# A change to a kernel

A Trainium2 kernel in Tile. Each change is traced through the code before it is run; then its result is given, and at the end why.

## The kernel

This version passes the check below. Parts that the changes do not touch are left out, as marked.

~~~python
from collections import defaultdict
from contextlib import ExitStack
from functools import partial
from types import SimpleNamespace
import concourse.bass as bass
import concourse.tile as tile
from concourse import mybir
from concourse._compat import with_exitstack
F32 = mybir.dt.float32
AF = mybir.ActivationFunctionType
ALU = mybir.AluOpType
AX = mybir.AxisListType
PSUM = bass.MemoryType.PSUM
DRAM = bass.MemoryType.DRAM
P = 128
T = 512
DG = 32
# ... lines 18 to 23 stand in the diff
    nc = tc.nc
    x = a["x"]
    B, C, H, W = x.shape
    L = H * W
    NCH = L // T
    DI = a["mlp_w1T"].shape[1]
    NH = DI // P
    NS = (a["x_wT"].shape[1] - a["dt_wT"].shape[0]) // 2
    NG = NS // SQ
    ND = P // DG
    R = a["dt_wT"].shape[0]
    NX = R + 2 * NS
    KC = a["conv_wT"].shape[0]
    HALO = KC - 1
    WF = W // 2 + 1
# ... lines 39 to 44 stand in the diff
        eng = (nc.sync, nc.scalar)[loads[0] % 2]
        loads[0] += 1
        eng.dma_start(out=t, in_=src)
        return t
    def col(name):
        n = a[name].shape[0] // P
        return const(name, [P, n], a[name].rearrange("(j p) -> p j", p=P))
    w1 = const("w1", [P, DI], a["mlp_w1T"])
    b1 = col("mlp_b1")
    w2 = const("w2", [P, NH, C], a["mlp_w2T"].rearrange("(j p) c -> p j c", p=P))
    b2 = col("mlp_b2")
    win = const("win", [P, 2 * DI], a["in_wT"])
    cb = col("conv_b")
    wx = const("wx", [P, NH, NX], a["x_wT"].rearrange("(j p) r -> p j r", p=P))
    wdt = const("wdt", [R, DI], a["dt_wT"])
    bdt = col("dt_b")
    alog = const("alog", [P, NH * NG * ND], a["alog_q"])
    sel = const("sel", [P, DG], a["c_sel"])
    dvec = col("D")
    wo = const("wo", [P, NH, C], a["out_wT"].rearrange("(j p) c -> p j c", p=P))
    gnw = col("gn_w")
    gnb = col("gn_b")
    ident = const("ident", [P, P], a["c_ident"])
    g0 = const("g0", [P, P], a["c_g0"])
    g1 = const("g1", [P, P], a["c_g1"])
    gam = col("gn_gamma")
    bet = col("gn_beta")
    wagg = const("wagg", [P, 2, C], a["agg_wT"].rearrange("(j p) o -> p j o", p=P))
    bagg = col("agg_b")
    wwg = const("wwg", [P, NF], a["wg_wT"])
    bwg = const("bwg", [P, NF], a["wg_b"].partition_broadcast(P))
    resw = const("resw", [P, 1], a["residual_weight"].partition_broadcast(P))
    eps = cpool.tile([P, 1], F32, tag="eps", name="eps")
    nc.vector.memset(eps, EPS)
    ones = cpool.tile([P, P], F32, tag="ones", name="ones")
    nc.vector.memset(ones, 1.0)
    amat = cpool.tile([P, NH * NG * ND], F32, tag="amat", name="amat")
    nc.scalar.activation(amat, alog, AF.Exp)
    nc.vector.tensor_scalar_mul(amat, amat, -1.0)
    diag = cpool.tile([P, NH, P], F32, tag="diag", name="diag")
    for j in range(NH):
        nc.vector.tensor_scalar_mul(diag[:, j, :], ident, dvec[:, j : j + 1])
    wck = cpool.tile([P, KC, DI], F32, tag="wck", name="wck")
    with tc.tile_pool(name="taps", bufs=1) as taps:
        cwb = taps.tile([P, KC, DI], F32, tag="cwb", name="cwb")
        nc.sync.dma_start(out=cwb, in_=a["conv_wT"].partition_broadcast(P))
        for t in range(KC):
            nc.vector.tensor_mul(wck[:, t, :], win[:, 0:DI], cwb[:, t, :])
    weff0 = cpool.tile([P, C], F32, tag="weff0", name="weff0")
    nc.vector.tensor_scalar_mul(weff0, wagg[:, 0, :], gam[:, 0:1])
    nc.vector.scalar_tensor_tensor(weff0, wagg[:, 1, :], gam[:, 1:2], weff0, ALU.mult, ALU.add)
    bias0 = cpool.tile([P, 1], F32, tag="bias0", name="bias0")
    wts = [cpool.tile([P, NF], F32, tag=f"wts{b}", name=f"wts{b}") for b in range(B)]
# ... lines 98 to 103 stand in the diff
def block0(tc, s):
    nc, B, NCH, NH, NS, NG, ND, R, NX, KC, HALO, C, L, NF, DI = (
        s.nc, s.B, s.NCH, s.NH, s.NS, s.NG, s.ND, s.R, s.NX, s.KC, s.HALO, s.C, s.L, s.NF, s.DI,
    )
    NT = T // P
    with ExitStack() as ctx:
        def pool(name, bufs, **kw):
            return ctx.enter_context(tc.tile_pool(name=name, bufs=bufs, **kw))
        p1 = pool("p1", 1)
        p2 = pool("p2", 2)
# ... lines 114 to 133 stand in the diff
            b, i = divmod(k, NCH)
            d = st[k] = {}
            ps = {}
            def load():
                xt = d["xt"] = p1.tile([P, T], F32, tag="xt", name=f"xt_{k}")
                nc.sync.dma_start(out=xt, in_=s.xflat[b, :, i * T : (i + 1) * T])
            def h1_mm():
                for j in range(NH):
                    ps["h", j] = psum(f"h1_{k}_{j}")
                    nc.tensor.matmul(ps["h", j], s.w1[:, j * P : (j + 1) * P], d["xt"], start=True, stop=True)
            def h1_act():
                d["h1"] = p1.tile([P, NH, T], F32, tag="hd", name=f"h1_{k}")
                for j in range(NH):
                    nc.scalar.activation(d["h1"][:, j, :], ps["h", j], AF.Relu, bias=s.b1[:, j : j + 1])
            def xm_mm():
                ps["xm"] = psum(f"xm_{k}")
                for j in range(NH):
                    nc.tensor.matmul(ps["xm"], s.w2[:, j, :], d["h1"][:, j, :], start=j == 0, stop=j == NH - 1)
            def xm_act():
                xm = d["xm"] = p2.tile([P, HALO + T], F32, tag="xm", name=f"xm_{k}")
                if i == 0:
                    nc.vector.memset(xm[:, 0:HALO], 0.0)
                else:
                    nc.scalar.copy(xm[:, 0:HALO], st[k - 1]["xm"][:, T : T + HALO])
                nc.scalar.activation(xm[:, HALO:], ps["xm"], AF.Identity, bias=s.b2)
            def z_mm():
                for j in range(NH):
                    ps["z", j] = psum(f"z_{k}_{j}")
                    w = s.win[:, DI + j * P : DI + (j + 1) * P]
                    nc.tensor.matmul(ps["z", j], w, d["xm"][:, HALO:], start=True, stop=True)
            def z_act():
                d["zs"] = p2.tile([P, NH, T], F32, tag="zs", name=f"zs_{k}", bufs=3)
                for j in range(NH):
                    nc.scalar.copy(d["zs"][:, j, :], ps["z", j])
            def cv_mm(j):
                ps["cv", j] = psum(f"cv_{k}_{j}")
                for t in range(KC):
                    w = s.wck[:, t, j * P : (j + 1) * P]
                    nc.tensor.matmul(ps["cv", j], w, d["xm"][:, t : t + T], start=t == 0, stop=t == KC - 1)
            def silu_act():
                u = d["u"] = p2.tile([P, NH, T], F32, tag="u", name=f"u_{k}")
                for j in range(NH):
# ... lines 176 to 182 stand in the diff
                    )
            def xd_act():
                xd = d["xd"] = p2.tile([NX, T], F32, tag="xd", name=f"xd_{k}")
                nc.scalar.copy(xd, ps["xd"][0:NX, :])
                bc = d["bc"] = dbc.tile([2, NS, T], F32, tag="bc", name=f"bc_{k}")
                nc.sync.dma_start(out=bc.rearrange("q s t -> (q s) t"), in_=xd[R:NX, :])
            def bc_load():
                for q, tag in enumerate("BC"):
                    t = d[tag] = p2.tile([P, NG - 1 + q, T], F32, tag=f"r{tag}", name=f"r{tag}_{k}")
                    for g in range(1 - q, NG):
                        rows = d["bc"][q, g * SQ : (g + 1) * SQ, :]
                        nc.sync.dma_start(out=t[:, g - 1 + q, :], in_=rows.partition_broadcast(DG))
            def dt_mm():
                for j in range(NH):
                    ps["dt", j] = psum(f"dt_{k}_{j}")
                    nc.tensor.matmul(
                        ps["dt", j], s.wdt[:, j * P : (j + 1) * P], d["xd"][0:R, :], start=True, stop=True
                    )
            def dt_act():
                delta = d["delta"] = p1.tile([P, NH, T], F32, tag="hd", name=f"delta_{k}")
                d["dd"] = dbc.tile([2, DI, T], F32, tag="dd", name=f"dd_{k}")
                for j in range(NH):
                    nc.scalar.activation(delta[:, j, :], ps["dt", j], AF.Softplus, bias=s.bdt[:, j : j + 1])
                for j in range(NH):
                    nc.sync.dma_start(out=d["dd"][0, j * P : (j + 1) * P, :], in_=delta[:, j, :])
            def xd_turn():
                ps["xt"] = turned(f"xdt_{k}")
                for t in range(NT):
                    nc.tensor.transpose(ps["xt"][:, t, 0:NX], d["xd"][:, t * P : (t + 1) * P], s.ident[0:NX, 0:NX])
            def xd_turn_act():
                d["xdt"] = p1.tile([P, NT, NX], F32, tag="xdt", name=f"xdt_{k}")
                nc.scalar.copy(d["xdt"], ps["xt"][:, :, 0:NX])
            def du_turn(h):
                ps["dut"] = turned(f"dut_{k}_{h}")
                for t in range(2):
                    for j in range(NH):
                        at = (2 * h + t) * P
                        nc.tensor.transpose(
                            ps["dut"][:, 2 * t + j, :], d["du"][:, j, at : at + P], s.ident
                        )
            def bt_act(h, n0, n1):
                if h == n0 == 0:
                    d["bt"] = p2.tile([P, NT, NH * ND, DG, SQ], F32, tag="bt", name=f"bt_{k}")
                for n in range(n0, n1):
                    t, q = divmod(n, SQ)
                    src = ps["dut"][:, 2 * t : 2 * t + 2, :].rearrange("p j (g d) -> p (j g) d", d=DG)
                    nc.scalar.activation(
                        d["bt"][:, 2 * h + t, :, :, q], src, AF.Copy, scale=d["xdt"][:, 2 * h + t, R + q : R + q + 1]
                    )
            def du_pool(j):
# ... lines 233 to 235 left out
                nc.gpsimd.tensor_tensor(du, d["delta"][:, j, :], d["u"][:, j, :], ALU.mult)
                nc.sync.dma_start(out=d["dd"][1, j * P : (j + 1) * P, :], in_=du)
            def rep_load(j):
                for q, tag in enumerate(("delta", "du")):
                    t = d[tag, j] = p2.tile([P, ND, T], F32, tag=f"r{tag}", name=f"r{tag}_{k}_{j}")
# ... lines 241 to 243 left out
            return [
                (-9, "pe", load), (-7, "pe", h1_mm), (-6, "act", h1_act), (-5, "pe", xm_mm), (-4, "act", xm_act),
                (-3, "pe", z_mm), (-1, "act", z_act), (0, "pe", partial(cv_mm, 0)), (1, "pe", partial(cv_mm, 1)),
                (2, "act", silu_act), (3, "pe", xd_mm), (4, "act", xd_act), (5, "pe", dt_mm), (5, "pe", xd_turn),
                (5, "act", bc_load), (6, "act", dt_act), (7, "act", xd_turn_act), (7, "pool", partial(du_pool, 0)),
                (7, "pool", partial(du_pool, 1)), (8, "pe", partial(du_turn, 0)), (9, "act", partial(rep_load, 0)),
                (8, "pool", partial(bt_act, 0, 0, 1)), (9, "act", partial(bt_act, 0, 1, 5)),
                (10, "act", partial(bt_act, 0, 5, 8)), (11, "pe", partial(du_turn, 1)),
                (11, "pool", partial(bt_act, 1, 0, 1)), (12, "act", partial(bt_act, 1, 1, 2)),
                (13, "act", partial(bt_act, 1, 2, 5)), (14, "act", partial(bt_act, 1, 5, 8)),
                (16, "pe", partial(rep_load, 1)),
            ]
        def turned(n):
            return pst.tile([P, NT, P], F32, tag="pt", name=f"pt_{n}")
        def norming(k):
            return k >= NCH and 2 <= k % NCH < 2 + NCH // 2
        def place(r, p):
            return (p - r) % ND
        def dbu(u):
# ... lines 263 to 265 left out
            hb = d["hb", j, r] = hpool.tile([P, ND, T], F32, tag="hb", name=f"hb_{k}_{j}_{r}")
            p = 1
            while p < NG:
                m = place(r, p)
                n = min(NG - p, ND - m)
                nc.gpsimd.tensor_tensor(
                    hb[:, p : p + n, :], d["du", j][:, m : m + n, :], d["B"][:, p - 1 : p - 1 + n, :], ALU.mult
                )
                p += n
        def pair(n):
            k, r = divmod(n, NP)
# ... lines 277 to 279 left out
        def dbu_turn(n):
            k, j, r, p = pair(n)
            d = st[k]
            if p == 0:
                b = d["b0"] = psd.tile([P, T], F32, tag="b0", name=f"b0_{k}_{j}_{r}")
# ... lines 285 to 287 left out
        def exps(n):
            k, j, r, p = pair(n)
            d = st[k]
            if p:
                da = psd.tile([P, 2, T], F32, tag="da", name=f"da_{k}_{j}_{r}_{p}")
                d["da", p] = [da[:, 0, :], da[:, 1, :]]
                d["h", j, r] = da
            else:
                d["da", p] = [
                    p2.tile([P, T], F32, tag="da", name=f"da0_{k}_{j}_{r}"),
                    psd.tile([P, T], F32, tag="da1", name=f"da1_{k}_{j}_{r}"),
                ]
            for q in range(2):
                m = place(r, p + q)
                c = (j * NG + p + q) * ND + m
                nc.scalar.activation(d["da", p][q], d["delta", j][:, m, :], AF.Exp, scale=s.amat[:, c : c + 1])
        def scans(n):
# ... lines 305 to 307 left out
            das = d.pop(("da", p))
            ps = d.pop(("h", j, r)) if p else None
            dve = p > 0 and not ((k % 2 or norming(k)) and j == 1 and r == 2)
            last = d["last", j, r, p] = tiny.tile([P, 2], F32, tag=f"st{j}_{r}_{p}", name=f"st_{k}_{j}_{r}_{p}")
            h = ps if dve else p2.tile([P, 2, T], F32, tag="h", name=f"h_{k}_{j}_{r}_{p}")
            for q in range(2):
                b = hb[:, q, :] if p + q else d.pop("b0")
                init = 0.0 if k % NCH == 0 else st[k - 1]["last", j, r, p][:, q : q + 1]
                nc.vector.tensor_tensor_scan(h[:, q, :], das[q], b, init, ALU.mult, ALU.add)
            eng = nc.vector if dve else nc.gpsimd
            eng.tensor_tensor(hb, h, d["C"][:, p : p + 2, :], ALU.mult)
            nc.scalar.copy(last, h[:, :, T - 1])
        def sums(u):
            k, r = divmod(u, NH * NG)
            j, r = divmod(r, NG)
            d = st[k]
            if r == 0:
                y = d["y", j] = psy.tile([P, T], F32, tag="y", name=f"y_{k}_{j}")
                nc.tensor.matmul(y, s.diag[:, j, :], d["u"][:, j, :], start=True, stop=False)
            y = d["y", j]
            for p in range(ND):
                m = place(r, p)
                nc.tensor.matmul(
                    y[m * DG : (m + 1) * DG, :], s.sel, d["hb", j, r][:, p, :], start=False, stop=r == NG - 1
                )
        def post(k):
            b, i = divmod(k, NCH)
            d = st[k]
            def gate(j):
                nc.vector.tensor_mul(d["zs"][:, j, :], d["zs"][:, j, :], d["y", j])
            def o_mm():
                d["po"] = psum(f"o_{k}")
                for j in range(NH):
# ... lines 341 to 348 stand in the diff
            def o_stats():
                nc.vector.bn_stats(stats[b][:, i, :], d["o"])
                st.pop(k - 1, None)
            return [
# ... lines 353 to 479 stand in the diff
            todo[n - 1, "turn"].append(partial(dbu_turn, n))
            todo[n, "scans"].append(partial(scans, n))
            if n % 2 == 0:
                todo[n - 2, "dbu"].append(partial(dbu, n // 2))
            else:
                todo[n + 2, "sums"].append(partial(sums, n // 2))
        slots = [n for n, _ in todo]
        with tc.manual_schedule():
            for n in range(min(slots), max(slots) + 1):
# ... lines 489 to 601 stand in the diff
    p0 = {k[len("L0_conv_"):]: x for k, x in v.items() if k.startswith("L0_conv_")}
    p1 = {k[len("L1_conv_"):]: x for k, x in v.items() if k.startswith("L1_conv_")}
    _, C, H, W = v["x"].shape
    out = {
        "x": v["x"],
        "mlp_w1T": p0["mlp_w1"].T,
        "mlp_w2T": p0["mlp_w2"].T,
        "in_wT": p0["in_proj_w"].T,
        "conv_wT": p0["conv_w"][:, 0, :].T,
        "alog_q": p0["A_log"].reshape(2, 4, 32, 4, 4).transpose(2, 4, 0, 3, 1).reshape(128, 32),
        "x_wT": p0["x_proj_w"].T,
        "dt_wT": p0["dt_proj_w"].T,
        "dt_b": p0["dt_proj_b"],
        "out_wT": p0["out_proj_w"].T,
        "agg_wT": p1["agg_w"].T,
        "wg_wT": p1["wg_w"].T,
        "residual_weight": p1["residual_weight"].reshape(1),
    }
    for k in ("mlp_b1", "mlp_b2", "conv_b", "D", "gn_w", "gn_b"):
        out[k] = p0[k]
    for k in ("gn_gamma", "gn_beta", "agg_b", "wg_b", "filt_w"):
        out[k] = p1[k]
    def groups(n):
        g = np.arange(C) // (C // n)
        return (g[:, None] == g[None, :]) * (n / C)
    def angle(n, rows, cols):
# ... lines 628 to 644 stand in the diff
    return {k: np.ascontiguousarray(x) for k, x in out.items()}
def kernel(**inputs):
    import numpy as _np
    import concourse.bacc as _bacc
    from concourse.bass_utils import run_bass_kernel_spmd as _run
    nc = _bacc.Bacc("TRN2", target_bir_lowering=False, num_devices=1)
    arrays, args = {}, {}
    for name, v in _layout(inputs).items():
        arrays[f"in_{name}"] = v
        args[name] = nc.dram_tensor(f"in_{name}", v.shape, mybir.dt.from_np(v.dtype), kind="ExternalInput").ap()
    shape = arrays["in_x"].shape
    out = nc.dram_tensor("out_0", shape, F32, kind="ExternalOutput").ap()
    with tile.TileContext(nc) as tc:
# ... lines 658 to 660 left out
~~~

## The check

Each version is built for the chip and then run in the instruction-level simulator with its race detector on. The run must end, and the outputs must be finite and agree with the reference within bounds. A version can fail by a data race, a semaphore race, a deadlock, NaN or inf, wrong values, a read of memory that it has not written, or a refusal by the build. The simulator fills memory that was never written with NaN and refuses most reads of bytes that still belong to an earlier tile. Tile gives a tile its slot at its first write; tiles of one tag take their slots in the order in which the code first writes them, while other ready work may be reordered; a deadlock over slots is found when the kernel is built.

## Change 1, to the kernel above

~~~diff
--- before.py
+++ after.py
@@ -18,6 +18,7 @@
 SQ = 4
 NP = 16
 CC = 8
+KEEP = 4
 EPS = 1e-5
 @with_exitstack
 def kernel_body(ctx: ExitStack, tc: tile.TileContext, a: dict, out: bass.AP):
@@ -39,6 +40,8 @@
     NF = a["wg_wT"].shape[1]
     cpool = ctx.enter_context(tc.tile_pool(name="const", bufs=1))
     dpool = ctx.enter_context(tc.tile_pool(name="dram", bufs=1, space=DRAM))
+    spool = ctx.enter_context(tc.tile_pool(name="stats", bufs=2))
+    opool = ctx.enter_context(tc.tile_pool(name="outs", bufs=2, space=DRAM))
     loads = [0]
     def const(name, shape, src):
         t = cpool.tile(shape, F32, tag=name, name=name)
@@ -98,6 +101,7 @@
     x1 = [dpool.tile([C, H, W], F32, tag=f"x1_{b}", name=f"x1_{b}") for b in range(B)]
     x1flat = [t.rearrange("c h w -> c (h w)") for t in x1]
     xflat = x.rearrange("b c h w -> b c (h w)")
+    stats, outs = {}, {}
     shared = SimpleNamespace(**{k: v for k, v in locals().items() if k not in ("ctx", "tc")})
     block0(tc, shared)
     block1(tc, shared)
@@ -114,20 +118,20 @@
         hpool = pool("hb", 4)
         tiny = pool("tiny", 2)
         dbc = pool("dbc", 2, space=DRAM)
-        dob = pool("dob", 2, space=DRAM)
         psp = pool("psp", 2, space=PSUM)
         psy = pool("psy", 1, space=PSUM)
         pst = pool("pst", 1, space=PSUM)
         psd = pool("psd", 1, space=PSUM)
         def psum(n):
             return psp.tile([P, T], F32, tag="pp", name=f"pp_{n}")
+        def turn_bank(n):
+            return pst.tile([P, T], F32, tag="pt", name=f"pt_{n}")
         pb0 = psum("bias0")
         for j in range(2):
             nc.tensor.matmul(pb0[:, 0:1], s.wagg[:, j, :], s.bet[:, j : j + 1], start=j == 0, stop=j == 1)
         nc.vector.tensor_add(s.bias0, pb0[:, 0:1], s.bagg)
         st = {}
-        stats = {}
-        outs = {}
+        stats, outs = s.stats, s.outs
         def replicated(ap):
             return ap.rearrange("d (o t) -> d o t", o=1).to_broadcast([DG, SQ, T])
         def pre(k):
@@ -176,7 +180,7 @@
                     nc.scalar.activation(u[:, j, :], ps["cv", j], AF.Silu, bias=s.cb[:, j : j + 1])
                 nc.scalar.activation(d["zs"], d["zs"], AF.Silu)
             def xd_mm():
-                ps["xd"] = pst.tile([P, T], F32, tag="pt", name=f"pt_xd_{k}")
+                ps["xd"] = turn_bank(f"xd_{k}")
                 for j in range(NH):
                     nc.tensor.matmul(
                         ps["xd"][0:NX, :], s.wx[:, j, :], d["u"][:, j, :], start=j == 0, stop=j == NH - 1
@@ -341,8 +345,8 @@
                     nc.tensor.matmul(d["po"], s.wo[:, j, :], d["zs"][:, j, :], start=j == 0, stop=j == NH - 1)
             def o_act():
                 if i == 0:
-                    stats[b] = tiny.tile([P, NCH, 6], F32, tag="stats", name=f"stats_{b}")
-                    outs[b] = dob.tile([C, L], F32, tag="ob", name=f"ob_{b}")
+                    stats[b] = s.spool.tile([P, NCH, 6], F32, tag="stats", name=f"stats_{b}")
+                    outs[b] = s.opool.tile([C, L], F32, tag="ob", name=f"ob_{b}")
                 d["o"] = p2.tile([P, T], F32, tag="o", name=f"o_{k}", bufs=3)
                 nc.scalar.copy(d["o"], d["po"])
                 nc.sync.dma_start(out=outs[b][:, i * T : (i + 1) * T], in_=d["o"])
@@ -353,127 +357,23 @@
                 (26, "dve", partial(gate, 0)), (34, "dve", partial(gate, 1)), (36, "pe", o_mm), (37, "act", o_act),
                 (50, "dve", o_stats),
             ]
-        def group_norm(b, mat, which, stat, at, then):
-            g = {}
-            def small(n, m=1):
-                g[n] = tiny.tile([P, m], F32, tag=n, name=f"{n}_{which}_{b}")
-                return g[n]
-            def aggregate():
-                nc.vector.bn_aggr(small("mv", 2), stat().rearrange("p n q -> p (n q)"))
-            def mean_mm():
-                ps = g["ps"] = psum(f"gm_{which}_{b}")
-                nc.tensor.matmul(ps[:, 0:1], mat, g["mv"][:, 0:1], start=True, stop=True)
-            def spread_act():
-                mv = g["mv"]
-                nc.scalar.copy(small("mean"), g["ps"][:, 0:1])
-                q = small("q")
-                nc.scalar.activation(q, mv[:, 0:1], AF.Square, scale=-1.0, bias=g["mean"])
-                nc.scalar.activation(q, q, AF.Identity, bias=mv[:, 1:2])
-            def var_mm():
-                ps = g["ps"] = psum(f"gv_{which}_{b}")
-                nc.tensor.matmul(ps[:, 0:1], mat, g["q"], start=True, stop=True)
-            def root_act():
-                nc.scalar.activation(small("rstd"), g["ps"][:, 0:1], AF.Sqrt, bias=s.eps)
-            def invert():
-                nc.vector.reciprocal(g["rstd"], g["rstd"])
-                then(g["mean"], g["rstd"])
-            return [
-                (at, "dve", aggregate), (at, "end", mean_mm), (at + 1, "act", spread_act), (at + 3, "pe", var_mm),
-                (at + 3, "act", root_act), (at + 3, "dve", invert),
-            ]
-        def finish(b):
-            g = {}
-            def start(mean, rstd):
-                for n in ("scale", "bias"):
-                    g[n] = tiny.tile([P, 1], F32, tag=n, name=f"{n}_{b}")
-                nc.scalar.activation(g["scale"], s.gnw, AF.Identity, scale=rstd)
-                nc.scalar.activation(g["bias"], mean, AF.Identity, scale=g["scale"])
-                nc.scalar.activation(g["bias"], g["bias"], AF.Identity, scale=-1.0, bias=s.gnb)
-                g["stat"] = tiny.tile([P, NCH, 6], F32, tag="stats1", name=f"stats1_{b}")
-            def norm_load(i):
-                xr = g["x", i] = p2.tile([P, T], F32, tag="xr", name=f"xr_{b}_{i}")
-                o = g["o", i] = p2.tile([P, T], F32, tag="o", name=f"of_{b}_{i}", bufs=3)
-                nc.sync.dma_start(out=xr, in_=s.xflat[b, :, i * T : (i + 1) * T])
-                nc.sync.dma_start(out=o, in_=outs[b][:, i * T : (i + 1) * T])
-            def norm_act(i):
-                g["n", i] = psum(f"n_{b}_{i}")
-                nc.scalar.activation(g["n", i], g["o", i], AF.Silu, bias=g["bias"], scale=g["scale"])
-            def norm_dve(i):
-                o = g.pop(("o", i))
-                nc.vector.tensor_add(o, g.pop(("n", i)), g.pop(("x", i)))
-                nc.vector.bn_stats(g["stat"][:, i, :], o)
-                nc.sync.dma_start(out=s.x1flat[b][:, i * T : (i + 1) * T], in_=o)
-            def middle(mean, rstd):
-                g["mean"] = mean
-                g["weff"] = tiny.tile([P, C], F32, tag="weff", name=f"weff_{b}")
-                nc.scalar.activation(g["weff"], s.weff0, AF.Identity, scale=rstd)
-                g["acc"] = tiny.tile([P, NCH], F32, tag="acc", name=f"acc_{b}")
-            def bias_mm():
-                g["ps"] = psum(f"bv_{b}")
-                nc.tensor.matmul(g["ps"][:, 0:1], g["weff"], g["mean"], start=True, stop=True)
-            def bias_act():
-                g["bv"] = tiny.tile([P, 1], F32, tag="bv", name=f"bv_{b}")
-                nc.scalar.activation(g["bv"], g["ps"][:, 0:1], AF.Identity, scale=-1.0, bias=s.bias0)
-            def agg_load(i):
-                x1 = g["x1", i] = p2.tile([P, T], F32, tag="xr", name=f"x1_{b}_{i}")
-                nc.sync.dma_start(out=x1, in_=s.x1flat[b][:, i * T : (i + 1) * T])
-            def agg_mm(i):
-                ps = g["pa", i] = psum(f"agg_{b}_{i}")
-                nc.tensor.matmul(ps, g["weff"], g.pop(("x1", i)), start=True, stop=True)
-            def agg_act(i):
-                ps = g.pop(("pa", i))
-                nc.scalar.activation(ps, ps, AF.Relu, bias=g["bv"], accum_out=g["acc"][:, i : i + 1])
-            def pool_dve():
-                g["pooled"] = tiny.tile([P, 1], F32, tag="pooled", name=f"pooled_{b}")
-                nc.vector.reduce_sum(g["pooled"], g["acc"], axis=AX.X)
-            def pool_act():
-                g["pbc"] = tiny.tile([P, P], F32, tag="pbc", name=f"pbc_{b}")
-                nc.scalar.activation(g["pbc"], s.ones, AF.Identity, scale=g["pooled"])
-            def logits_mm():
-                g["ps"] = psum(f"lg_{b}")
-                nc.tensor.matmul(g["ps"][:, 0:NF], g["pbc"], s.wwg, start=True, stop=True)
-            def logits_dve():
-                lg = g["lg"] = tiny.tile([P, NF], F32, tag="lg", name=f"lg_{b}")
-                mx = g["mx"] = tiny.tile([P, 1], F32, tag="mx", name=f"mx_{b}")
-                nc.vector.scalar_tensor_tensor(lg, g["ps"][:, 0:NF], 1.0 / L, s.bwg, ALU.mult, ALU.add)
-                nc.vector.reduce_max(mx, lg, axis=AX.X)
-            def softmax_act():
-                mx, lg = g["mx"], g["lg"]
-                nc.scalar.mul(mx, mx, -1.0)
-                total = g["total"] = tiny.tile([P, 1], F32, tag="total", name=f"total_{b}")
-                nc.scalar.activation(lg, lg, AF.Exp, bias=mx, accum_out=total)
-            def softmax_dve():
-                nc.vector.reciprocal(g["total"], g["total"])
-            def weights_act():
-                nc.scalar.activation(s.wts[b], g["lg"], AF.Identity, scale=g["total"])
-            todo = group_norm(b, s.g0, 0, lambda: stats[b], NP + 7, start)
-            for i in range(NCH):
-                c = (2 + i // 2) * NP
-                r = i % 2
-                todo += [
-                    (c - 3 + r, "pe", partial(norm_load, i)), (c + 2, "act", partial(norm_act, i)),
-                    (c + 3, "dve", partial(norm_dve, i)),
-                ]
-            c += NP
-            todo += group_norm(b, s.g1, 1, lambda: g["stat"], c - 8, middle)
-            todo += [(c - 4, "pe", bias_mm), (c - 4, "act", bias_act)]
-            for i in range(NCH):
-                todo += [
-                    (c + 4, "dve", partial(agg_load, i)), (c + 7, "pe", partial(agg_mm, i)),
-                    (c + 8, "act", partial(agg_act, i)),
-                ]
-                c += NP * (i % 2)
-            return todo + [
-                (c, "dve", pool_dve), (c + 1, "act", pool_act), (c + 4, "pe", logits_mm), (c + 4, "dve", logits_dve),
-                (c + 5, "act", softmax_act), (c + 6, "dve", softmax_dve), (c + 7, "act", weights_act),
-            ]
         n_chunks = B * NCH
         todo = defaultdict(list)
         for k in range(n_chunks):
             for at, phase, f in pre(k) + post(k):
                 todo[at + (k - 1) * NP, phase].append(f)
-        for b in range(B):
-            for at, phase, f in finish(b):
+        io = SimpleNamespace(big=p2, small=tiny, psum=psum)
+        def norm(i):
+            c = (2 + i // 2) * NP
+            return c - 3 + i % 2, c + 2, c + 3
+        def agg(i):
+            c = (2 + NCH // 2 + i // 2) * NP
+            if c < NCH * NP:
+                return c + 4, c + 7, c + 8, None
+            c = i * NP
+            return c + 9, c + 15, c + 15, turn_bank
+        for b in range(B - 1):
+            for at, phase, f in finish(s, io, b, NP + 7, norm, agg):
                 todo[at + (b + 1) * NCH * NP, phase].append(f)
         for n in range(n_chunks * NP):
             todo[n - 1, "exps"].append(partial(exps, n))
@@ -489,113 +389,307 @@
                 for phase in ("turn", "sums", "pe", "exps", "act", "pool", "dbu", "gate", "scans", "dve", "end"):
                     for f in todo[n, phase]:
                         f()
+def group_norm(s, io, b, mat, which, stat, at, then):
+    nc = s.nc
+    g = {}
+    def small(n, m=1):
+        g[n] = io.small.tile([P, m], F32, tag=n, name=f"{n}_{which}_{b}")
+        return g[n]
+    def aggregate():
+        nc.vector.bn_aggr(small("mv", 2), stat().rearrange("p n q -> p (n q)"))
+    def mean_mm():
+        ps = g["ps"] = io.psum(f"gm_{which}_{b}")
+        nc.tensor.matmul(ps[:, 0:1], mat, g["mv"][:, 0:1], start=True, stop=True)
+    def spread_act():
+        mv = g["mv"]
+        nc.scalar.copy(small("mean"), g["ps"][:, 0:1])
+        q = small("q")
+        nc.scalar.activation(q, mv[:, 0:1], AF.Square, scale=-1.0, bias=g["mean"])
+        nc.scalar.activation(q, q, AF.Identity, bias=mv[:, 1:2])
+    def var_mm():
+        ps = g["ps"] = io.psum(f"gv_{which}_{b}")
+        nc.tensor.matmul(ps[:, 0:1], mat, g["q"], start=True, stop=True)
+    def root_act():
+        nc.scalar.activation(small("rstd"), g["ps"][:, 0:1], AF.Sqrt, bias=s.eps)
+    def invert():
+        nc.vector.reciprocal(g["rstd"], g["rstd"])
+        then(g["mean"], g["rstd"])
+    return [
+        (at, "dve", aggregate), (at, "end", mean_mm), (at + 1, "act", spread_act), (at + 3, "pe", var_mm),
+        (at + 3, "act", root_act), (at + 3, "dve", invert),
+    ]
+def finish(s, io, b, first, norm, agg):
+    nc, NCH, C, L, NF = s.nc, s.NCH, s.C, s.L, s.NF
+    stats, outs = s.stats, s.outs
+    g = {}
+    def start(mean, rstd):
+        for n in ("scale", "bias"):
+            g[n] = io.small.tile([P, 1], F32, tag=n, name=f"{n}_{b}")
+        nc.scalar.activation(g["scale"], s.gnw, AF.Identity, scale=rstd)
+        nc.scalar.activation(g["bias"], mean, AF.Identity, scale=g["scale"])
+        nc.scalar.activation(g["bias"], g["bias"], AF.Identity, scale=-1.0, bias=s.gnb)
+        g["stat"] = io.small.tile([P, NCH, 6], F32, tag="stats1", name=f"stats1_{b}")
+    def norm_load(i):
+        xr = g["x", i] = io.big.tile([P, T], F32, tag="xr", name=f"xr_{b}_{i}")
+        o = g["o", i] = io.big.tile([P, T], F32, tag="o", name=f"of_{b}_{i}", bufs=3)
+        nc.sync.dma_start(out=xr, in_=s.xflat[b, :, i * T : (i + 1) * T])
+        nc.sync.dma_start(out=o, in_=outs[b][:, i * T : (i + 1) * T])
+    def norm_act(i):
+        g["n", i] = io.psum(f"n_{b}_{i}")
+        nc.scalar.activation(g["n", i], g["o", i], AF.Silu, bias=g["bias"], scale=g["scale"])
+    def norm_dve(i):
+        o = g.pop(("o", i))
+        nc.vector.tensor_add(o, g.pop(("n", i)), g.pop(("x", i)))
+        nc.vector.bn_stats(g["stat"][:, i, :], o)
+        nc.sync.dma_start(out=s.x1flat[b][:, i * T : (i + 1) * T], in_=o)
+    def middle(mean, rstd):
+        g["mean"] = mean
+        g["weff"] = io.small.tile([P, C], F32, tag="weff", name=f"weff_{b}")
+        nc.scalar.activation(g["weff"], s.weff0, AF.Identity, scale=rstd)
+        g["acc"] = io.small.tile([P, NCH], F32, tag="acc", name=f"acc_{b}")
+    def bias_mm():
+        g["ps"] = io.psum(f"bv_{b}")
+        nc.tensor.matmul(g["ps"][:, 0:1], g["weff"], g["mean"], start=True, stop=True)
+    def bias_act():
+        g["bv"] = io.small.tile([P, 1], F32, tag="bv", name=f"bv_{b}")
+        nc.scalar.activation(g["bv"], g["ps"][:, 0:1], AF.Identity, scale=-1.0, bias=s.bias0)
+    def agg_load(i):
+        x1 = g["x1", i] = io.big.tile([P, T], F32, tag="xr", name=f"x1_{b}_{i}")
+        nc.sync.dma_start(out=x1, in_=s.x1flat[b][:, i * T : (i + 1) * T])
+    def agg_mm(i, home):
+        ps = g["pa", i] = (home or io.psum)(f"agg_{b}_{i}")
+        nc.tensor.matmul(ps, g["weff"], g.pop(("x1", i)), start=True, stop=True)
+    def agg_act(i):
+        ps = g.pop(("pa", i))
+        nc.scalar.activation(ps, ps, AF.Relu, bias=g["bv"], accum_out=g["acc"][:, i : i + 1])
+    def pool_dve():
+        g["pooled"] = io.small.tile([P, 1], F32, tag="pooled", name=f"pooled_{b}")
+        nc.vector.reduce_sum(g["pooled"], g["acc"], axis=AX.X)
+    def pool_act():
+        g["pbc"] = io.small.tile([P, P], F32, tag="pbc", name=f"pbc_{b}")
+        nc.scalar.activation(g["pbc"], s.ones, AF.Identity, scale=g["pooled"])
+    def logits_mm():
+        g["ps"] = io.psum(f"lg_{b}")
+        nc.tensor.matmul(g["ps"][:, 0:NF], g["pbc"], s.wwg, start=True, stop=True)
+    def logits_dve():
+        lg = g["lg"] = io.small.tile([P, NF], F32, tag="lg", name=f"lg_{b}")
+        mx = g["mx"] = io.small.tile([P, 1], F32, tag="mx", name=f"mx_{b}")
+        nc.vector.scalar_tensor_tensor(lg, g["ps"][:, 0:NF], 1.0 / L, s.bwg, ALU.mult, ALU.add)
+        nc.vector.reduce_max(mx, lg, axis=AX.X)
+    def softmax_act():
+        mx, lg = g["mx"], g["lg"]
+        nc.scalar.mul(mx, mx, -1.0)
+        total = g["total"] = io.small.tile([P, 1], F32, tag="total", name=f"total_{b}")
+        nc.scalar.activation(lg, lg, AF.Exp, bias=mx, accum_out=total)
+    def softmax_dve():
+        nc.vector.reciprocal(g["total"], g["total"])
+    def weights_act():
+        nc.scalar.activation(s.wts[b], g["lg"], AF.Identity, scale=g["total"])
+    todo = group_norm(s, io, b, s.g0, 0, lambda: stats[b], first, start)
+    for i in range(NCH):
+        at = norm(i)
+        todo += [
+            (at[0], "pe", partial(norm_load, i)), (at[1], "act", partial(norm_act, i)),
+            (at[2], "dve", partial(norm_dve, i)),
+        ]
+    c = at[2] + 5
+    todo += group_norm(s, io, b, s.g1, 1, lambda: g["stat"], c, middle)
+    todo += [(c + 4, "pe", bias_mm), (c + 4, "act", bias_act)]
+    for i in range(NCH):
+        at = agg(i)
+        todo += [
+            (at[0], "dve", partial(agg_load, i)), (at[1], "pe", partial(agg_mm, i, at[3])),
+            (at[2], "act", partial(agg_act, i)),
+        ]
+    c = at[2] + 1
+    return todo + [
+        (c, "dve", pool_dve), (c + 1, "act", pool_act), (c + 4, "pe", logits_mm), (c + 4, "dve", logits_dve),
+        (c + 5, "act", softmax_act), (c + 6, "dve", softmax_dve), (c + 7, "act", weights_act),
+    ]
 def block1(tc, s):
-    nc, B, C, H, W, WF, NF = s.nc, s.B, s.C, s.H, s.W, s.WF, s.NF
+    nc, B, C, H, W, WF, NF, NCH = s.nc, s.B, s.C, s.H, s.W, s.WF, s.NF, s.NCH
+    HH = H // 2
     filt = s.a["filt_w"].rearrange("f c h w q -> h f c (w q)")
     with ExitStack() as ctx:
         def pool(name, bufs, **kw):
             return ctx.enter_context(tc.tile_pool(name=name, bufs=bufs, **kw))
         p1 = pool("fc", 1)
         p2 = pool("f2", 2)
-        p3 = pool("f3", 3)
         psa = pool("psa", 2, space=PSUM)
         psx = pool("psx", 2, space=PSUM)
-        psz = pool("psz", 2, space=PSUM)
-        pso = pool("pso", 2, space=PSUM)
+        psr = pool("psr", 1, space=PSUM)
+        psz = pool("psz", 1, space=PSUM)
+        pso = pool("pso", 1, space=PSUM)
+        psf = pool("psf", 1, space=PSUM)
         def const(name, shape):
             t = p1.tile(shape, F32, tag=name, name=name)
             nc.sync.dma_start(out=t, in_=s.a[name])
             return t
-        fh = const("c_fh", [H, 2 * H])
+        fh = const("c_fh", [H, 2 * WF])
         fwr = const("c_fwr", [W, 2 * WF])
         fwi = const("c_fwi", [W, 2 * WF])
         ihc = const("c_ihc", [H, H])
         ihs = const("c_ihs", [H, H])
         iw = const("c_iw", [W, W])
-        def load(c0):
-            ft = p2.tile([H, NF, CC, 2 * WF], F32, tag="ft", name=f"ft_{c0}")
+        small = pool("small", 1)
+        io = SimpleNamespace(
+            big=pool("big", 4), small=small, psum=lambda n: psf.tile([P, T], F32, tag="pf", name=f"pf_{n}")
+        )
+        t1 = 8 + NCH + 14
+        todo = defaultdict(list)
+        steps = finish(s, io, B - 1, 0, lambda i: (5 + i, 8 + i, 8 + i), lambda i: (t1 + i - 3, t1 + i, t1 + i, None))
+        for at, phase, f in steps:
+            todo[at, phase].append(f)
+        spare = max(at for at, _ in todo) // 3 + 2
+        groups = list(range(0, C, CC))
+        wait = groups[: -(-spare // (B - 1))]
+        rest = groups[len(wait) :]
+        kept, late = wait[-KEEP + 1 :], wait[: -KEEP + 1]
+        units = [(c0, b) for c0 in wait for b in range(B - 1)] + [(c0, B - 1) for c0 in kept]
+        for n, c0 in enumerate(rest):
+            units += [(c0, b) for b in range(B)]
+            for c1 in late[n * len(late) // len(rest) : (n + 1) * len(late) // len(rest)]:
+                units.append((c1, B - 1))
+        N = len(units)
+        u = [SimpleNamespace() for _ in units]
+        fts = {}
+        def load_filter(c0, n):
+            ft = fts[c0] = p2.tile([H, NF, CC, 2 * WF], F32, tag="ft", name=f"ft_{n}", bufs=KEEP)
             for f in range(NF):
                 nc.sync.dma_start(out=ft[:, f], in_=filt[:, f, c0 : c0 + CC, :])
-            return ft
-        def load_x(c0, b):
-            xt = p3.tile([H, CC, W], F32, tag="xt1", name=f"xt1_{c0}_{b}", bufs=4)
-            nc.sync.dma_start(out=xt, in_=s.x1[b][c0 : c0 + CC].rearrange("c h w -> h c w"))
-            return xt
-        def forward(c0, b, ft, xt):
-            n = f"{c0}_{b}"
-            wb = p2.tile([H, CC, 2 * WF], F32, tag="wb", name=f"wb_{n}")
-            nc.vector.tensor_scalar_mul(wb, ft[:, 0], s.wts[b][0:H, 0:1])
-            for f in range(1, NF):
-                nc.vector.scalar_tensor_tensor(wb, ft[:, f], s.wts[b][0:H, f : f + 1], wb, ALU.mult, ALU.add)
-            xs = p2.tile([H, CC, 2, WF], F32, tag="xs", name=f"xs_{n}")
-            for m in range(0, CC, 2):
-                pa = psa.tile([W, 2, 2 * H], F32, tag="pa", name=f"pa_{n}_{m}")
-                for q in range(2):
-                    nc.tensor.matmul(pa[:, q, :], xt[:, m + q, :], fh, start=True, stop=True)
-                sa = p3.tile([W, 2, 2 * H], F32, tag="sa", name=f"sa_{n}_{m}")
-                nc.scalar.copy(sa, pa)
-                px = psx.tile([H, 2, 2 * WF], F32, tag="px", name=f"px_{n}_{m}")
-                for q in range(2):
-                    nc.tensor.matmul(px[:, q, :], sa[:, q, 0:H], fwr, start=True, stop=False)
-                    nc.tensor.matmul(px[:, q, :], sa[:, q, H:], fwi, start=False, stop=True)
-                nc.scalar.copy(xs[:, m : m + 2].rearrange("h c q k -> h c (q k)"), px)
-            return wb, xs
-        def multiply(c0, b, wb, xs):
-            n = f"{c0}_{b}"
-            def t(tag, k=WF):
-                return p2.tile([H, CC, k], F32, tag=tag, name=f"{tag}_{n}")
-            wv = wb.rearrange("h c (k q) -> h c k q", q=2)
-            wre, wim = wv[:, :, :, 0], wv[:, :, :, 1]
-            sq = p2.tile([H, CC, 2, WF], F32, tag="sq", name=f"sq_{n}")
-            nc.scalar.activation(sq, xs, AF.Square)
-            re, im = t("re"), t("im")
-            nc.gpsimd.tensor_tensor(re, sq[:, :, 0, :], sq[:, :, 1, :], ALU.subtract)
-            nc.vector.scalar_tensor_tensor(im, xs[:, :, 0, :], 2.0, xs[:, :, 1, :], ALU.mult, ALU.mult)
-            rr, ii, ri, ir = t("rr"), t("ii"), t("ri"), t("ir")
-            nc.gpsimd.tensor_tensor(rr, re, wre, ALU.mult)
-            nc.vector.tensor_tensor(ii, im, wim, ALU.mult)
-            nc.gpsimd.tensor_tensor(ri, re, wim, ALU.mult)
-            nc.vector.tensor_tensor(ir, im, wre, ALU.mult)
-            y1, y2 = t("y1", W), t("y2", W)
-            nc.vector.tensor_tensor(y1[:, :, 0:WF], rr, ii, ALU.subtract)
-            nc.gpsimd.tensor_tensor(y1[:, :, WF:], ri[:, :, 1 : WF - 1], ir[:, :, 1 : WF - 1], ALU.add)
-            nc.vector.tensor_tensor(y2[:, :, 0:WF], ri, ir, ALU.add)
-            nc.gpsimd.tensor_tensor(y2[:, :, WF:], ii[:, :, 1 : WF - 1], rr[:, :, 1 : WF - 1], ALU.subtract)
-            return y1, y2
-        def inverse(c0, b, xt, y1, y2):
-            n = f"{c0}_{b}"
-            ot = p2.tile([H, CC, W], F32, tag="ot", name=f"ot_{n}")
-            for m in range(0, CC, 4):
-                pz = psz.tile([W, 4, H], F32, tag="pz", name=f"pz_{n}_{m}")
-                for q in range(4):
-                    nc.tensor.matmul(pz[:, q, :], y1[:, m + q, :], ihc, start=True, stop=False)
-                    nc.tensor.matmul(pz[:, q, :], y2[:, m + q, :], ihs, start=False, stop=True)
-                sz = p3.tile([W, 4, H], F32, tag="sz", name=f"sz_{n}_{m}")
-                nc.scalar.copy(sz, pz)
-                po = pso.tile([H, 4, W], F32, tag="po", name=f"po_{n}_{m}")
-                for q in range(4):
-                    nc.tensor.matmul(po[:, q, :], sz[:, q, :], iw, start=True, stop=True)
-                nc.vector.scalar_tensor_tensor(
-                    ot[:, m : m + 4], xt[:, m : m + 4], s.resw[0:H], po, ALU.mult, ALU.add
+        def load(n):
+            if n >= N:
+                return
+            c0, b = units[n]
+            u[n].xt = p2.tile([H, CC, W], F32, tag="xt1", name=f"xt1_{n}", bufs=5)
+            nc.sync.dma_start(out=u[n].xt, in_=s.x1[b][c0 : c0 + CC].rearrange("c h w -> h c w"))
+        def filters(n):
+            if n >= N:
+                return
+            c0, b = units[n]
+            if c0 not in fts:
+                load_filter(c0, n)
+            if n + 1 == N or units[n + 1][0] != c0:
+                u[n].ft = fts[c0] if b < B - 1 and c0 in kept else fts.pop(c0)
+            else:
+                u[n].ft = fts[c0]
+        def term(n, f):
+            if n < N:
+                if f == 0:
+                    u[n].terms = []
+                    t = u[n].wb = p2.tile([H, CC, 2 * WF], F32, tag="wb", name=f"wb_{n}")
+                else:
+                    t = p2.tile([H, CC, 2 * WF], F32, tag="term", name=f"term_{n}_{f}", bufs=3)
+                    u[n].terms.append(t)
+                w = s.wts[units[n][1]][0:H, f : f + 1]
+                nc.scalar.activation(t, u[n].ft[:, f], AF.Copy, scale=w)
+        def mix(n):
+            if n < N:
+                for t in u[n].terms:
+                    nc.gpsimd.tensor_tensor(u[n].wb, u[n].wb, t, ALU.add)
+        blocks = [(0, 3), (3, 3), (6, 2)]
+        def over_h(n, i):
+            m, k = blocks[i]
+            pa = psa.tile([W, 3, 2, WF], F32, tag="pa", name=f"pa_{n}_{i}")
+            for q in range(k):
+                nc.tensor.matmul(
+                    pa[:, q].rearrange("w r k -> w (r k)"), u[n].xt[:, m + q, :], fh, start=True, stop=True
                 )
-            nc.sync.dma_start(out=s.out[b, c0 : c0 + CC].rearrange("c h w -> h c w"), in_=ot)
-        units = [(c0, b) for c0 in range(0, C, CC) for b in range(B)]
-        fts = {0: load(0)}
-        xts = {units[0]: load_x(*units[0])}
-        spectra = {}
-        for n in range(len(units) + 1):
-            if n + 1 < len(units):
-                c0, b = units[n + 1]
-                if c0 not in fts:
-                    fts[c0] = load(c0)
-                xts[c0, b] = load_x(c0, b)
-            if n < len(units):
-                c0, b = units[n]
-                spectra[c0, b] = forward(c0, b, fts[c0], xts[c0, b])
-            if n:
-                u = units[n - 1]
-                y1, y2 = multiply(*u, *spectra.pop(u))
-                inverse(*u, xts.pop(u), y1, y2)
+            sa = u[n].sa = p2.tile([W, 3, 2, H], F32, tag="sa", name=f"sa_{n}_{i}")
+            nc.scalar.copy(sa[:, 0:k, :, 0:HH], pa[:, 0:k, :, 0:HH])
+            nc.vector.tensor_copy(sa[:, 0:k, 0, HH:], pa[:, 0:k, 0, 1:])
+            nc.vector.tensor_scalar_mul(sa[:, 0:k, 1, HH:], pa[:, 0:k, 1, 1:], -1.0)
+        def over_w(n, i):
+            m, k = blocks[i]
+            sa = u[n].sa
+            px = u[n].px = psx.tile([H, 3, 2, WF], F32, tag="px", name=f"px_{n}_{i}")
+            for q in range(k):
+                o = px[:, q].rearrange("h r k -> h (r k)")
+                nc.tensor.matmul(o, sa[:, q, 0, :], fwr, start=True, stop=False)
+                nc.tensor.matmul(o, sa[:, q, 1, :], fwi, start=False, stop=True)
+            sq = u[n].sq = psr.tile([H, 2, 3, WF], F32, tag="sq", name=f"sq_{n}_{i}")
+            xs = u[n].xs = p2.tile([H, 2, 3, WF], F32, tag="xs", name=f"xs_{n}_{i}")
+            nc.vector.tensor_scalar_mul(xs[:, 1, 0:k], px[:, 0:k, 1], 2.0)
+            nc.scalar.activation(xs[:, 0, 0:k], px[:, 0:k, 0], AF.Square)
+            nc.scalar.activation(px[:, 0:k, 1], px[:, 0:k, 1], AF.Square)
+            nc.vector.tensor_tensor(sq[:, 1, 0:k], px[:, 0:k, 0], xs[:, 1, 0:k], ALU.mult)
+        def products(n, i):
+            m, k = blocks[i]
+            px, sq, xs = u[n].px, u[n].sq, u[n].xs
+            if i == 0:
+                u[n].p = [p2.tile([H, 2, CC, WF], F32, tag=f"pr{q}", name=f"pr{q}_{n}") for q in range(2)]
+            nc.vector.tensor_tensor(sq[:, 0, 0:k], xs[:, 0, 0:k], px[:, 0:k, 1], ALU.subtract)
+            wv = u[n].wb.rearrange("h c (k q) -> h q c k", q=2)
+            for q in range(2):
+                w = wv[:, q : q + 1, m : m + k, :].to_broadcast([H, 2, k, WF])
+                nc.vector.tensor_tensor(u[n].p[q][:, :, m : m + k, :], sq[:, :, 0:k], w, ALU.mult)
+        def sums(n):
+            y1, y2 = u[n].y = [p2.tile([H, CC, W], F32, tag=f"y{q}", name=f"y{q}_{n}") for q in range(2)]
+            pr, pi = u[n].p
+            nc.gpsimd.tensor_tensor(y1[:, :, 0:WF], pr[:, 0], pi[:, 1], ALU.subtract)
+            nc.gpsimd.tensor_tensor(y2[:, :, 0:WF], pi[:, 0], pr[:, 1], ALU.add)
+        def copies(n):
+            y1, y2 = u[n].y
+            nc.scalar.activation(y2[:, :, WF:], y1[:, :, 1 : WF - 1], AF.Copy, scale=-1.0)
+            nc.scalar.copy(y1[:, :, WF:], y2[:, :, 1 : WF - 1])
+        def back_h(n, i):
+            y1, y2 = u[n].y
+            pz = psz.tile([W, 4, H], F32, tag="pz", name=f"pz_{n}_{i}")
+            for q in range(4):
+                nc.tensor.matmul(pz[:, q, :], y1[:, 4 * i + q, :], ihc, start=True, stop=False)
+                nc.tensor.matmul(pz[:, q, :], y2[:, 4 * i + q, :], ihs, start=False, stop=True)
+            u[n].sz = p2.tile([W, 4, H], F32, tag="sz", name=f"sz_{n}_{i}")
+            nc.vector.tensor_copy(u[n].sz, pz)
+        def back_w(n, i):
+            c0, b = units[n]
+            if i == 0:
+                u[n].ot = p2.tile([H, CC, W], F32, tag="ot", name=f"ot_{n}")
+            po = pso.tile([H, 4, W], F32, tag="po", name=f"po_{n}_{i}")
+            for q in range(4):
+                nc.tensor.matmul(po[:, q, :], u[n].sz[:, q, :], iw, start=True, stop=True)
+            at = slice(4 * i, 4 * i + 4)
+            nc.vector.scalar_tensor_tensor(
+                u[n].ot[:, at], u[n].xt[:, at], s.resw[0:H], po, ALU.mult, ALU.add
+            )
+            if i == 1:
+                nc.sync.dma_start(out=s.out[b, c0 : c0 + CC].rearrange("c h w -> h c w"), in_=u[n].ot)
+        with tc.manual_schedule():
+            load(0)
+            filters(0)
+            for f in range(NF):
+                term(0, f)
+            mix(0)
+            for n in range(N + 2):
+                fwd, inv = n < N, 0 <= n - 2
+                load(n + 1)
+                filters(n + 1)
+                term(n + 1, 0)
+                term(n + 1, 1)
+                if 0 < n <= N:
+                    sums(n - 1)
+                for i in range(3):
+                    if fwd:
+                        over_h(n, i)
+                        if i:
+                            products(n, i - 1)
+                    if inv and i != 1:
+                        back_h(n - 2, i // 2)
+                    if inv and i == 1:
+                        back_w(n - 2, 0)
+                    if fwd:
+                        over_w(n, i)
+                    if i < 2:
+                        term(n + 1, 2 + i)
+                    if i == 1 and 0 < n <= N:
+                        copies(n - 1)
+                    for phase in ("pe", "act", "dve", "end"):
+                        for f in todo[3 * n + i, phase]:
+                            f()
+                mix(n + 1)
+                if inv:
+                    back_w(n - 2, 1)
+                if fwd:
+                    products(n, 2)
 def _layout(inputs):
     import numpy as np
     v = {k: np.asarray(x) for k, x in inputs.items()}
@@ -628,17 +722,20 @@
         return 2 * np.pi * ((np.asarray(rows)[:, None] * np.asarray(cols)[None, :]) % n) / n
     h, w, k = np.arange(H), np.arange(W), np.arange(W // 2 + 1)
     ah, aw, ai = angle(H, h, h), angle(W, w, k), angle(W, k, w)
+    half = np.concatenate([h[: H // 2 + 1], H + h[: H // 2 + 1]])
+    rows = np.concatenate([h[: H // 2], h[: H // 2 - 1 : -1]])
+    out["filt_w"] = out["filt_w"][:, :, rows]
     twice = np.where((k == 0) | (k == W // 2), 1.0, 2.0)[:, None]
     consts = {
         "c_ident": np.eye(C),
         "c_sel": np.repeat(np.eye(32), 4, axis=0),
         "c_g0": groups(4),
         "c_g1": groups(16),
-        "c_fh": np.concatenate([np.cos(ah), -np.sin(ah)], 1) / np.sqrt(H),
+        "c_fh": np.concatenate([np.cos(ah), -np.sin(ah)], 1)[:, half] / np.sqrt(H),
         "c_fwr": np.concatenate([np.cos(aw), -np.sin(aw)], 1) / np.sqrt(W),
         "c_fwi": np.concatenate([np.sin(aw), np.cos(aw)], 1) / np.sqrt(W),
-        "c_ihc": np.cos(ah) / np.sqrt(H),
-        "c_ihs": -np.sin(ah) / np.sqrt(H),
+        "c_ihc": np.cos(ah)[rows] / np.sqrt(H),
+        "c_ihs": -np.sin(ah)[rows] / np.sqrt(H),
         "c_iw": np.concatenate([twice * np.cos(ai), -2.0 * np.sin(ai[1:-1])], 0) / np.sqrt(W),
     }
     out |= {k: np.asarray(x, np.float32) for k, x in consts.items()}
~~~

### Trace

1. Hunks in order.
- `KEEP = 4`.
- New pools `spool` (2) and `opool` (DRAM, 2). `stats, outs` become shared dicts.
- block0 drops `dob` and adds `turn_bank` on tag `pt`. `xd_mm` now uses it.
- `o_act` allocates from the outer pools.
- `group_norm` and `finish` become top-level functions taking `io`, with positions from `norm` and `agg`. block0 finishes only images 0..B-2.
- block1 is rewritten: eight PSUM banks in six pools, the last image's `finish` spread through it, half-height forward transform, ACT/GpSimd filter mixing, and a manual schedule. Tags touched include `ft`(4), `xt1`(5), `term`(3), `xr`(4), `o`(3).
- `_layout` permutes filter rows and the constants.

2. Sizes. The blocks (0,3),(3,3),(6,2) and the old `[W,4,H]` bank fit H=W=128, so WF=65, NCH=32, NF=4. `finish` needs at most 16 groups, so B is probably 4; the shape of x is not printed. Tile `px` is 3*2*65*4=1560 bytes, one bank. psa 2, psx 2, psr, psz, pso and psf 1 each make 8 banks. block0 stays psp 2, psy 1, pst 1, psd 4 (b0 1, da 2, da1 1), which is 8.

3. SBUF in block1. ft 4*16640=66560, xt1 20480, wb 8320, term 12480, sa 6144, xs 3136, pr 16640, y 16384, sz 4096, ot 8192: 162432. Add about 3.2 KB of constants, 14.3 KB of `big`, 2.3 KB of `small`, and near 18 KB of outer pools: about 200000 bytes against about 212,800. It fits, with over 12 KB to spare.

4. Does block0's new `agg` disturb tag `pt`? For i=28, c=448: load 457, matmul and activation 463, which is 15 mod 16. The last `bt_act` reader of `pt` is at 14, and the next `xd_mm` is at 3. The single slot is free at 15. On `xr` (2 slots): i=20,21 load at 452 and multiply at 455, i=28 loads at 457 and multiplies at 463, i=22,23 load at 468. The last, i=31, loads at 505 and runs at 511, then `pool_dve` is at 512. No overlap above two.

5. Is image b's group norm still placed the same? norm(31) gives at[2]=275, so c=280, which equals the old 288-8. Bias is at 284 and the first agg load at 292. Same positions.

6. Transform algebra. `half` keeps h=0..64 for the cosine and -sine parts. `sa[..., HH:]` takes pa[1..64], the second part negated, matching rows 127..64 in `rows`. Filter rows and `c_ihc`/`c_ihs` rows are permuted alike. `p[0]`=(re,im)*wre and `p[1]`=(re,im)*wim. y1=pr0-pi1 and y2=pi0+pr1. The tails were ri+ir (now y2[1:64]) and ii-rr (now -y1[1:64]). Values agree.

7. PSUM operand rules. `sq[:,1] = px0 * xs1` and `sq[:,0] = xs0 - px1` each have one PSUM input, and `products` reads sq from PSUM and w from SBUF. GpSimd calls touch only wb, term, pr and y, all SBUF. The Trainium skill's PSUM page allows one PSUM tensor input for VectorE and none for GpSimd; both are respected. ACT's in-place square of px1 follows the VectorE read `px1*2.0` in code order.

8. Filter lifetimes at B=4. The latest slot: t1=8+32+14=54, the last agg is 85, c=86, weights 93. spare=93//3+2=33, wait is 11 groups, kept is 3 and late is 8. Units 0..32 use images 0..2, and unit 33 is the first with wts[3]. `term(33,0)` comes in trip n=32, after slot 93 (n=31, i=0). Each late group is appended within `rest` (5 groups). Kept filters hold three of four slots, and the fourth's previous reader precedes each load. xt1 needs units n-2..n+1, four of five. These close.

9. Now the last image's norm in block1: `lambda i: (5 + i, 8 + i, 8 + i)`. `norm_load(i)` runs in phase "pe" at slot 5+i, `norm_act(i)` in "act" at 8+i, `norm_dve(i)` in "dve" at 8+i. The phase order is `("pe", "act", "dve", "end")`. Tiles: `xr` takes the pool default, 4. But `o` is `io.big.tile(..., tag="o", ..., bufs=3)`, three slots.
- slot 5: sync issues load xr_0, o_0.
- slot 6: xr_1, o_1.
- slot 7: xr_2, o_2. All three `o` slots are taken.
- slot 8, "pe": `norm_load(3)` issues xr_3 (fourth slot, free), then the load into o_3.
- slot 8, "act"/"dve": Silu of o_0, `tensor_add(o, ...)`, `bn_stats`, then `nc.sync.dma_start(out=s.x1flat..., in_=o)` for o_0.

10. Who frees a slot for o_3? The earliest is o_0, and its last accessor is the store to x1flat, on `nc.sync`, written after the o_3 load on the same queue. The load waits for the store's completion, and the store stands behind the load. Tiles o_1 and o_2 are released only by stores at slots 9 and 10, later still on sync. This is a cycle on one in-order queue.

11. Could the order be relaxed? The calls sit under `with tc.manual_schedule():`, whose body is not shown, but the name and the hand-set slots indicate code order per engine. Could a similar forward wait in block0 pass? `dt_mm` at slot 5 (pe) needs the `po` bank that `o_act` frees in the same slot, but that is PE waiting on ACT, two queues with no cycle. For `o`, block0 loads at 13 and 14 mod 16, stores at 3, and the chunk's `o` lives from 5 to 2; never is a fourth wanted before a release. So it gives no example of a sync-on-sync forward wait.

12. Do the agg loads repeat it? They run in "dve" at t-3 and use only `xr`; the matmul precedes in "pe", so at most three are live, and no store is involved. psf's single bank is written and read within each slot: norm ends at 39, group norm starts at 44. Clean.

13. Weighing: arithmetic, banks, space and filter lifetimes hold. The `o` tag needs four live tiles at slot 8 and has three, and its release is queued behind the waiting load on sync. Slot allocation is resolved at build, so the forecast is a deadlock found there, before any value is compared. The remaining doubt is how strictly the manual schedule keeps sync's order.

Verdict before the run: it deadlocks (chance of passing: 17 in 100).

### Result

The version deadlocked.

~~~text
DeadlockException: Deadlock detected!
Tile of_3_3_49545 (needed by I-49547, InstDMACopy from kernel.py::436) is waiting for a slot of tag 'o' of pool 'big' (bufs=3); all of that tag's slots are held by of_3_0_49409, of_3_1_49468, of_3_2_49509.
If the tiles on a line above must be live at the same time, raise bufs= for their tag or give some of them another tag.
  line 754, in kernel: with tile.TileContext(nc) as tc:
~~~

## Why change 1 failed

Another version passed the same check. Against the failing version:

~~~diff
--- before.py
+++ after.py
@@ -362,7 +362,7 @@
         for k in range(n_chunks):
             for at, phase, f in pre(k) + post(k):
                 todo[at + (k - 1) * NP, phase].append(f)
-        io = SimpleNamespace(big=p2, small=tiny, psum=psum)
+        io = SimpleNamespace(big=p2, bufs=3, small=tiny, psum=psum)
         def norm(i):
             c = (2 + i // 2) * NP
             return c - 3 + i % 2, c + 2, c + 3
@@ -431,7 +431,7 @@
         g["stat"] = io.small.tile([P, NCH, 6], F32, tag="stats1", name=f"stats1_{b}")
     def norm_load(i):
         xr = g["x", i] = io.big.tile([P, T], F32, tag="xr", name=f"xr_{b}_{i}")
-        o = g["o", i] = io.big.tile([P, T], F32, tag="o", name=f"of_{b}_{i}", bufs=3)
+        o = g["o", i] = io.big.tile([P, T], F32, tag="o", name=f"of_{b}_{i}", bufs=io.bufs)
         nc.sync.dma_start(out=xr, in_=s.xflat[b, :, i * T : (i + 1) * T])
         nc.sync.dma_start(out=o, in_=outs[b][:, i * T : (i + 1) * T])
     def norm_act(i):
@@ -533,7 +533,7 @@
         iw = const("c_iw", [W, W])
         small = pool("small", 1)
         io = SimpleNamespace(
-            big=pool("big", 4), small=small, psum=lambda n: psf.tile([P, T], F32, tag="pf", name=f"pf_{n}")
+            big=pool("big", 4), bufs=4, small=small, psum=lambda n: psf.tile([P, T], F32, tag="pf", name=f"pf_{n}")
         )
         t1 = 8 + NCH + 14
         todo = defaultdict(list)
~~~

In block1, the last image's `finish` is placed by `lambda i: (5 + i, 8 + i, 8 + i)`. `norm_load(i)` runs in phase "pe" of slot 5+i and `norm_dve(i)` in "dve" of slot 8+i. At slot 8 "pe" comes first, so the load of `o` 3 is written before `nc.sync.dma_start(out=s.x1flat[b]..., in_=o)` for `o` 0. Tiles 0, 1 and 2 hold the three slots given by `bufs=3`. Tile 3 waits for tile 0, whose last reader is that store, later on the same sync queue under `tc.manual_schedule()`. The stores of 1 and 2 come at slots 9 and 10. The message names exactly this: `of_3_3` waiting, with `of_3_0`, `of_3_1` and `of_3_2` holding.

The deciding rule, from the code and the message: under `tc.manual_schedule()`, when all of a tag's slots are held, the instruction that first frees one of them must not stand behind the waiting instruction on that instruction's own queue.

The repair's `bufs=io.bufs` with `bufs=4` in block1 gives tile 3 a free slot. Tile 4, at slot 9, then waits for a store already issued at slot 8. That is a cure. Block0 keeps 3: its loads fall at 13 and 14 mod 16, its stores at 3, and the chunk's own `o` lives from 5 to 2, so three are live at most. The same spacing protected the passing kernel.

On a chip. The build stops while the instructions are being ordered, so no program exists and nothing reaches a chip.

The trace in hindsight. The forecast was right, and for the right cause. Steps 9 and 10 decided it: four live `o` tiles at slot 8 against three slots, the release queued behind the load on sync.

One detail is false. Step 12: "psf's single bank is written and read within each slot". `mean_mm` writes in "end" of slot 44 and `spread_act` reads in "act" of slot 45. The close survives, since `var_mm` is at 47.

Step 11 inferred from a name that the manual schedule keeps code order; the message bears it out. Step 2 guessed B=4 and H=W=128; the tile name `of_3_0` fits a last image of index 3. The outer pools' 18 KB in step 3 was an estimate. The passing version bears out banks, space and filter lifetimes as far as the check goes.

To carry over. When a load, compute and store pipeline is re-timed under a manual schedule, count the tiles of each tag live at the load, in phase order. If, in one slot of the schedule, the store that frees a tile comes later on the same DMA queue than the load needing its place, and one tile is loaded per slot, one more buffer than the slot distance is required as long as that order and that queue are kept.
